# A change to a kernel

A Trainium2 kernel in raw Bass. Each change is traced through the code before it is run; then its result is given, and at the end why.

## The inputs

From the reference program:

~~~python
kernel_name = 'mk_seq_preln_d2_jaxref_r4_d866c9'
~~~

The reference program's inputs, by name, type and shape:

~~~text
L0_attn_x: float32 [16, 512, 256]
L0_attn_w_qkv: float32 [256, 768]
L0_attn_b_qkv: float32 [768]
L0_attn_w_out: float32 [256, 256]
L0_attn_b_out: float32 [256]
L0_ffn_U1: float32 [256, 64]
L0_ffn_V1: float32 [64, 1024]
L0_ffn_b1: float32 [1024]
L0_ffn_U2: float32 [1024, 64]
L0_ffn_V2: float32 [64, 256]
L0_ffn_b2: float32 [256]
L1_attn_Wqkv: float32 [16, 48]
L1_attn_bqkv: float32 [48]
L1_attn_Wr: float32 [256, 256]
L1_attn_br: float32 [256]
L1_ffn_w_up: float32 [1024, 256]
L1_ffn_w_down: float32 [256, 1024]
~~~

## The kernel

This version passes the check below. Parts that the changes do not touch are left out, as marked.

~~~python
from contextlib import ExitStack
import numpy as np
import concourse.bass as bass
from concourse import mybir
F32 = mybir.dt.float32
BF16 = mybir.dt.bfloat16
ALU = mybir.AluOpType
ACT = mybir.ActivationFunctionType
AX_X = mybir.AxisListType.X
P = 128
Q_PARTS = (0, 0, 1, 0, 2, 1)
K_PARTS = (0, 1, 0, 2, 0, 1)
MASK_SCORE = -1.0e9
MASK_DENOM = -1.0e18
MASK_DROP = -1.0e30
F_IDENT, F_TRI, F_ONES, F_NORM, F_COUNT = 0, 128, 256, 384, 416
F_COLS = 420
B_IDENT, B_DENOM, B_SCORE, B_MAX1 = 0, 128, 256, 384
# ... lines 19 to 29 left out
    row, col = i[:, None], i[None, :]
# ... lines 31 to 38 left out
    def wait_ge(self, sem, value):
        name = sem.name
        if value > self.passed.get(name, 0):
            self.e.wait_ge(sem, value)
            self.passed[name] = value
# ... lines 44 to 47 left out
        self.nc, self.B, self.L, self.D = nc, B, L, D
        self.T = L // P
        sb = lambda n, s, d=F32: ctx.enter_context(nc.sbuf_tensor(n, s, d))
        self.x = sb("x", [P, B * self.T, D])
        self.cf = sb("const_f_sb", [P, F_COLS])
# ... lines 53 to 59 left out
        self.ident = self.cf[:, F_IDENT:F_IDENT + P]
        self.ones = self.cf[:, F_ONES:F_ONES + P]
# ... lines 62 to 85 left out
def turn_blocks(e, bank, src_of, pair, ident):
    for tt in range(2):
        for c in range(2):
            i = e.transpose(bank[:, c * 256 + tt * P:c * 256 + (tt + 1) * P],
                            src_of(2 * pair + tt)[:, c * P:(c + 1) * P], ident)
    return i
H, HD = 16, 16
HALF = 8
GROUP = 4
STACK = 6 * HD
# ... lines 96 to 99 left out
    for pair in range(2):
# ... lines 101 to 107 left out
N_UNITS = len(UNITS)
PAIR_UNITS = N_UNITS // 2
HALF_UNITS = 2 * N_UNITS
WHERE = {(h, ib): (u, off) for u, segs in enumerate(UNITS) for h, ib, off in segs}
ATTEND = ((3,), (2,), (1, 0))
BACK_LAG = 6
TURN_SLOT = 3
S_BUFS, INV_BUFS, PROB_BUFS = 10, 6, 13
M_BUFS = 3
# ... lines 117 to 120 left out
def m_col(h, ib):
    return (h % 2) * 4 + ib
# ... lines 123 to 126 left out
def product(e, net, n, bank, qs, ks, rows, mask, stacks=2):
    g, u = divmod(n, N_UNITS)
    s = (g // 2) % stacks
    for k, (h, ib, off) in enumerate(UNITS[u]):
        w, hh = (ib + 1) * P, (g % 2) * GROUP + h
        i = e.matmul(bank[:, off:off + w], qs[0:rows, s, hh, ib * P:(ib + 1) * P],
                     ks[0:rows, s, hh, 0:w], start=(k == 0), stop=mask is None, skip_group_check=True)
        if mask is not None:
            i = e.matmul(bank[:, off + w - P:off + w], net.ident_b, net.mask(mask),
                         start=False, stop=True, skip_group_check=True)
    return i
def attend(e, g, part, o_bank, values_ones, prob, bufs=PROB_BUFS, stacks=2):
    vs, base = (g // 2) % stacks, g * N_UNITS
    for ib in ATTEND[part]:
        for jb in range(ib + 1):
            for h in range(GROUP):
                u, off = WHERE[h, ib]
# ... lines 144 to 148 left out
class AttentionWeights:
    def __init__(self, net, ctx, kind, args):
        self.net, self.kind, self.args = net, kind, args
        sb = lambda n, s: ctx.enter_context(net.nc.sbuf_tensor(f"{kind}_{n}", s, F32))
        D = net.D
        ratio = kind == "ratio"
        self.w_in = sb("w_in", [P, 2, 3 * D] if ratio else [P, 3, P])
        self.bias_qk = sb("bias_qk", [P, 4 if ratio else 2])
        self.bias_v = sb("bias_v", [P, D])
# ... lines 158 to 162 left out
    def zero(self, q):
        q.e.memset(self.w_in[:, :, :], 0.0).then_inc(self.zeroed)
    def load(self, q):
        a, D = self.args, self.net.D
        if self.kind == "ratio":
            q.e.dma_start(self.w_in[:, :, :], a["w_in"].rearrange("(c p) n -> p c n", p=P)).then_inc(self.sem, 16)
# ... lines 169 to 175 left out
                q.e.dma_start(self.w_in[r, :, r], a["w_in"].rearrange("e (k d) -> e k d", k=3)).then_inc(self.sem, 16)
# ... lines 177 to 185 left out
    net.x_loaded = [ctx.enter_context(nc.semaphore(f"x{b}_loaded")) for b in range(net.B)]
# ... lines 187 to 213 left out
def ratio_prep(b, what):
    order = ["x0", "x1"] + [f"{k}{m}" for m in range(2) for k in ("q", "k", "n", "va", "vb")]
    return len(order) * b + order.index(what) + 1
def ratio_group_at(n, groups):
    g, at = divmod(n - RATIO_GROUP, N_UNITS)
    return g if at == 0 and 0 <= g < groups else None
def ratio_row_at(n, rows):
    for step, at in enumerate(RATIO_ROW):
        b, off = divmod(n - at, 2 * HALF_UNITS)
# ... lines 223 to 226 left out
    half, at = divmod(n, HALF_UNITS)
# ... lines 228 to 231 left out
def ratio_part_at(n, slots, rows):
    for part, at in enumerate(slots):
        b, off = divmod(n - at, 2 * HALF_UNITS)
# ... lines 235 to 237 left out
def ratio_post_uses(total):
    order = []
# ... lines 240 to 247 left out
def ratio_shared_uses(total):
    halves = total // HALF_UNITS
    order = [("prep", ratio_prep(0, what)) for what in ("x0", "x1", "q0", "k0", "n0", "va0", "vb0")]
# ... lines 251 to 261 left out
        b, at = ratio_row_at(n, halves // 2)
# ... lines 263 to 265 left out
def ratio_attention(net, w, x_dram):
    nc, B, L, D, T = net.nc, net.B, net.L, net.D, net.T
    halves, total = 2 * B, 2 * B * HALF_UNITS
    post = ratio_post_uses(total)
    uses = ratio_shared_uses(total)
    use_at = {use: i for i, use in enumerate(uses)}
    with ExitStack() as ctx:
        s = semaphores(nc, ctx, "ratio", RATIO_SEMS)
        sb = lambda n, sh, d=F32: ctx.enter_context(nc.sbuf_tensor(f"ratio_{n}", sh, d))
        qs = sb("q_stack", [P, 2, HALF, L], BF16)
        ks = sb("k_stack", [P, 2, HALF, L], BF16)
        xnT = sb("xn_T", [P, 2, L])
        xn = sb("xn", [P, 2, D])
        parts = sb("parts", [P, 2, 3, L], BF16)
        rest = sb("rest", [P, L])
        n_rest = sb("norm_rest", [64, L])
        values_ones = sb("v_ones", [P, 2, T, HALF, 32])
        prob = sb("prob", [P, PROB_BUFS, L])
        o_group = sb("o_group", [P, L])
        o_tok = sb("o_tok", [P, T, D])
        oT = sb("o_T", [P, 2, L // 2])
        rec = sb("rec_den", [P, T, GROUP])
        mx = sb("max_cols", [P, M_BUFS, 8])
# ... lines 289 to 296 left out
        shared_banks, dot_banks, exp_banks, o_bank = (bk[0], bk[6], bk[7]), bk[1:3], bk[3:5], bk[5]
# ... lines 298 to 308 left out
        sides = "qk"
        gathered = lambda half: (s[f"gathered{half % 2}"], 16 * (14 * (half // 2 + 1) - 2 * (half % 2 == 0)))
        def pe(q):
# ... lines 312 to 338 left out
            def values(half, pair):
                b, m = divmod(half, 2)
                use = ratio_prep(b, f"v{'ab'[pair]}{m}")
                q.wait_ge(s["prep_read"], use - 1)
                q.wait_ge(*left("prep", use))
                for tt in range(2):
                    t = 2 * pair + tt
                    for c in range(2):
                        i = e.matmul(shared("prep", use)[:, tt * P:(tt + 1) * P], xnT[:, c, t * P:(t + 1) * P],
                                     w.w_in[:, c, 2 * D + m * P:2 * D + (m + 1) * P], start=(c == 0), stop=(c == 1))
                i.then_inc(s["prep_filled"])
# ... lines 350 to 355 left out
            def dots(n):
# ... lines 357 to 360 left out
            def turn(n):
                bank = exp_banks[n % 2]
# ... lines 363 to 434 left out
        def act(q):
# ... lines 436 to 465 left out
            def split(half, side):
                b, m = divmod(half, 2)
                bias = w.bias_qk[:, 2 * side + m:2 * side + m + 1]
                q.wait_ge(w.sem, w.loaded)
                q.wait_ge(s["prep_filled"], ratio_prep(b, f"{sides[side]}{m}"))
                q.wait_ge(s[f"parts_{sides[side]}"], 48 * half)
                filled = prepared(b, f"{sides[side]}{m}")
                e.activation(parts[:, side, 0, :], filled[:, :], ACT.Identity, bias=bias).then_inc(s["hi"])
                q.wait_ge(s["prep_filled"], ratio_prep(b - 1, f"n{m}") if b else 0)
                e.activation(sq[:, side, :], filled[:, :], ACT.Square, bias=bias).then_inc(s["squares"])
# ... lines 476 to 517 left out
        def dve(q):
# ... lines 519 to 529 left out
            def split(half, side):
                m, at = half % 2, 2 * half + side
                q.wait_ge(s["squares"], at + 1)
                q.wait_ge(s["lo"], at)
                e.scalar_tensor_tensor(out=rest[:, :], in0=prepared(half // 2, f"{sides[side]}{m}")[:, :], scalar=w.bias_qk[:, 2 * side + m:2 * side + m + 1],
                                       in1=parts[:, side, 0, :], op0=ALU.add, op1=ALU.subtract).then_inc(s["prep_read"])
                q.wait_ge(s["prep_read"], ratio_prep(half // 2, f"{sides[side]}{m}"))
                q.wait_ge(s[f"parts_{sides[side]}"], 48 * half)
                e.tensor_copy(parts[:, side, 1, :], rest[:, :]).then_inc(s["mid"])
# ... lines 539 to 541 left out
                e.tensor_tensor(n_rest[:, :], prepared(half // 2, f"n{half % 2}")[0:64, :], n_parts[:, 0, :], ALU.subtract).then_inc(s["prep_read"])
# ... lines 543 to 546 left out
            def values(half, pair):
                b, m = divmod(half, 2)
                by_head = lambda a: a.rearrange("p (h d) -> p h d", h=HALF)
                q.wait_ge(w.sem, w.loaded)
                q.wait_ge(s["v_ones"], 1)
                use = ratio_prep(b, f"v{'ab'[pair]}{m}")
                q.wait_ge(s["prep_filled"], use)
                q.wait_ge(s["attended"], 3 * (2 * half - 2))
                for tt in range(2):
                    i = e.tensor_tensor(values_ones[:, half % 2, 2 * pair + tt, :, 0:HD], by_head(shared("prep", use)[:, tt * P:(tt + 1) * P]),
                                        by_head(w.bias_v[:, m * P:(m + 1) * P]), ALU.add)
                i.then_inc(s["prep_read"])
# ... lines 559 to 565 left out
            def maxima(n):
# ... lines 567 to 575 left out
            def finish_group(g):
                b, gb = divmod(g, 4)
# ... lines 578 to 588 left out
            def add_row(b, pair):
# ... lines 590 to 592 left out
                e.tensor_tensor(xs, shared("projected", b, pair)[:, :].rearrange("p (t d) -> p t d", t=2), xs, ALU.add).then_inc(s["post_read"])
# ... lines 594 to 603 left out
            ones = lambda stack: stack[STACK:P, :, :, :].rearrange("p s h t -> p (s h t)").bitcast(F32)
# ... lines 605 to 608 left out
            e.memset(ones(qs), TWO_ONES).then_inc(s["q_ones"])
# ... lines 610 to 616 left out
            for n in range(total + 2 * HALF_UNITS):
# ... lines 618 to 635 left out
                if b is not None:
                    q.wait_ge(s["post_read"], post["projected", b, pair])
                    net.pair_stats(q, b, pair, net.stats_out, s["out_stats"], s["out_aggr"])
        def pool(q):
            e = q.e
            def split(half, side):
                q.wait_ge(s["mid"], 2 * half + side + 1)
                e.tensor_tensor(parts[:, side, 2, :], rest[:, :], parts[:, side, 1, :], ALU.subtract).then_inc(s["lo"])
# ... lines 644 to 646 left out
            def less(n):
                pair = n // PAIR_UNITS
                q.wait_ge(s["maxima"], n + 1)
# ... lines 650 to 659 left out
            ones = lambda stack: stack[STACK:P, :, :, :].rearrange("p s h t -> p (s h t)").bitcast(F32)
            e.memset(ones(ks), TWO_ONES).then_inc(s["k_ones"])
            q.wait_ge(s["k_ones"], 1)
            e.memset(values_ones[:, :, :, :, HD:32], 1.0).then_inc(s["v_ones"])
# ... lines 664 to 666 left out
            for n in range(total + 2 * HALF_UNITS):
# ... lines 668 to 673 left out
                if b is not None:
# ... lines 675 to 677 left out
                    e.tensor_tensor(xs, xs, w.bias_o[:, :], ALU.add).then_inc(s["x_bias"])
        def sp(q):
            e = q.e
            def send_parts(half, side):
# ... lines 682 to 685 left out
                for part in range(3):
                    e.dma_start(part_dram[side][half % 2][part].rearrange("d h t -> h d t"),
                                parts[:, side, part, :]).then_inc(s[f"parts_{sides[side]}"], 16)
            def send_norms(half, side):
# ... lines 690 to 693 left out
                e.dma_start(norm_dram[side][half % 2].rearrange("r h t -> h r t"),
                            n_parts[32 * side:32 * side + HALF, :, :]).then_inc(s[f"norms_{sides[side]}"], 16)
            def gather_parts(half, side, heads, sem):
                st = half % 2
                q.wait_ge(s[f"parts_{sides[side]}"], 48 * (half + 1))
                q.wait_ge(s["dots"], (half - 1) * HALF_UNITS)
# ... lines 700 to 747 left out
            @block.tensor
            def _(e):
                pe(Seq(e))
ZEROED_LAG = 18
FOLD_PROBS = 12
# ... lines 753 to 764 stand in the diff
def row_at(n, rows):
    for step, at in enumerate(ROW_STEPS):
        b, off = divmod(n - at, 2 * HALF_UNITS)
        if off == 0 and 0 <= b < rows:
            return b, step
    return None, None
def bias_at(n, rows):
    for t in range(4):
        b, off = divmod(n - BIAS_FROM - t, 2 * HALF_UNITS)
# ... lines 774 to 776 left out
def out_stats_at(n, rows):
    for pair, at in enumerate(OUT_STATS):
        b, off = divmod(n - at, 2 * HALF_UNITS)
        if off == 0 and 0 <= b < rows:
            return b, pair
    return None, None
# ... lines 783 to 789 stand in the diff
        b, at = row_at(n, total // HALF_UNITS // 2)
        if b is not None:
            order.append((("turned", "projected")[at % 2], b, at // 2))
# ... lines 793 to 806 stand in the diff
            order.append(("x", half // 2 + 1, Z_TURN_AT.index(at)))
        if half + 2 < halves and at in Z_SPLIT_AT:
            order.append(("qk"[Z_SPLIT_AT.index(at)], half + 2))
        if half + 1 < halves and at == Z_SUFFIX_AT:
            order.append(("s", half + 1))
    return {use: i + 1 for i, use in enumerate(order)}
def zeroed_attention(net, w):
    nc, B, L, D, T = net.nc, net.B, net.L, net.D, net.T
    halves, total = 2 * B, 2 * B * HALF_UNITS
    post = fold_uses(total)
    prep = zeroed_prep_uses(B)
    with ExitStack() as ctx:
        s = semaphores(nc, ctx, "zeroed", ZEROED_SEMS)
        sb = lambda n, sh, d=F32: ctx.enter_context(nc.sbuf_tensor(f"zeroed_{n}", sh, d))
        qs = sb("q_stack", [P, STACKS, HALF, L], BF16)
        ks = sb("k_stack", [P, STACKS, HALF, L], BF16)
        xnT = sb("xn_T", [P, 2, L])
        xn = sb("xn", [P, 2, D])
        parts = sb("parts", [P, 2, 3, L], BF16)
        rest = sb("rest", [P, L])
# ... lines 827 to 833 stand in the diff
        neg = sb("neg_max", [P, FOLDS, 8])
        m_rest = sb("m_rest", [P, 8])
# ... lines 836 to 841 stand in the diff
        part_dram = [[nc.dram_tensor(f"zeroed_parts_{c}{i}", [3, HD, HALF, L], BF16, kind="Internal").ap() for i in range(2)]
                     for c in "qk"]
        bk = net.banks
        dot_banks, exp_banks, o_bank, prep_bank, post_bank = bk[0:3], bk[3:5], bk[5], bk[6], bk[7]
        sides = "qk"
        gathered = lambda half: (s[f"gathered{half % STACKS}"], 16 * 12 * (half // STACKS + 1))
        folded = lambda pair: (s[f"m_folded{pair % 4}"], 16 * (pair // 4 + 1))
        by_head = lambda a: a.rearrange("p (h d) -> p h d", h=HALF)
        def pe(q):
            e = q.e
            def turn_x(b, pair):
                q.wait_ge(s["xn"], 2 * b + pair + 1)
                q.wait_ge(s["prep_read"], prep["x", b, pair] - 1)
                turn_blocks(e, prep_bank, lambda t: xn[:, t % 2, :], pair, net.ident).then_inc(s["prep_filled"])
            def project(half, side):
# ... lines 857 to 884 stand in the diff
                q.wait_ge(*folded(pair))
                q.wait_ge(s["prob"], n - 1)
                first = True
                for h, ib, off in UNITS[u]:
                    wd, hh = (ib + 1) * P, (g % 2) * GROUP + h
                    for jb in range(ib + 1):
                        i = e.matmul(bank[:, off + jb * P:off + (jb + 1) * P], ks[0:STACK + FOLD_ROWS, st, hh, jb * P:(jb + 1) * P],
# ... lines 892 to 894 left out
            def turn_maxima(pair):
                q.wait_ge(s["m_lo"], pair + 1)
                q.wait_ge(s["post_read"], post["maxima", pair] - 1)
                e.transpose(post_bank[:, 0:P // 2].bitcast(BF16), m_parts[:, pair % TURNED, :], net.ident_b).then_inc(s["post_filled"])
            def turn_group(g):
                q.wait_ge(s["o_group"], g + 1)
                q.wait_ge(s["post_read"], post["group", g] - 1)
                for t in range(T):
                    i = e.transpose(post_bank[:, t * P:(t + 1) * P], o_group[:, t * P:(t + 1) * P], net.ident)
                i.then_inc(s["post_filled"])
# ... lines 905 to 911 stand in the diff
                    for c in range(2):
                        i = e.matmul(post_bank[:, tt * D:(tt + 1) * D], oT[:, c, tt * P:(tt + 1) * P],
# ... lines 914 to 921 stand in the diff
                    turn_x(half // 2 + 1, Z_TURN_AT.index(at))
                if half + 2 < halves and at in Z_SPLIT_AT:
                    project(half + 2, Z_SPLIT_AT.index(at))
                if half + 1 < halves and at == Z_SUFFIX_AT:
                    suffix_sums(half + 1)
            turn_x(0, 0)
# ... lines 928 to 935 stand in the diff
                if n < total:
# ... lines 937 to 943 stand in the diff
                    turn_group(g)
                b, step = row_at(n, B)
                if b is not None:
                    (project_row if step % 2 else turn_row)(b, step // 2)
                if 0 <= n - ZEROED_LAG < total:
                    shift(n - ZEROED_LAG)
# ... lines 950 to 956 stand in the diff
            e = q.e
            def root(b):
                cols = slice(b * T, (b + 1) * T)
                e.activation(net.rstd[:, cols], net.mean_var[:, cols, 1], ACT.Ln, bias=net.eps_ln[:, :]).then_inc(s["log_var"])
                q.wait_ge(s["log_var"], b + 1)
                e.activation(net.rstd[:, cols], net.rstd[:, cols], ACT.Exp, scale=-0.5).then_inc(s["rstd"])
            def keep_x(b, pair):
                q.wait_ge(s["prep_filled"], prep["x", b, pair])
                e.activation(xnT[:, :, pair * 256:(pair + 1) * 256],
                             prep_bank[:, :].rearrange("p (c t) -> p c t", c=2), ACT.Copy).then_inc(s["prep_read"])
            def split(half, side):
                q.wait_ge(w.sem, w.loaded)
# ... lines 969 to 974 stand in the diff
                e.activation(suffix[:, half % STACKS, :, :], prep_bank[:, :].rearrange("p (t d) -> p t d", t=T),
                             ACT.Copy).then_inc(s["prep_read"])
            def masked_weight(pair):
                ms = pair % FOLDS
                q.wait_ge(s["m_neg"], pair + 1)
                q.wait_ge(s["masked_part"], (pair - FOLDS) // 2 + 1)
# ... lines 981 to 987 left out
            def keep_maxima(pair):
                q.wait_ge(s["post_filled"], post["maxima", pair])
                q.wait_ge(*folded(pair - TURNED))
                e.activation(mT[:, pair % TURNED, :], post_bank[0:8 * FOLD_ROWS, 0:P // 2].bitcast(BF16), ACT.Copy).then_inc(s["post_read"])
            def fold(pair):
# ... lines 993 to 995 left out
                q.wait_ge(s["post_read"], post["maxima", pair])
                q.wait_ge(s["shifted"], (pair + 1 - 4 * STACKS) * PAIR_UNITS)
                if pair >= 4:
                    q.wait_ge(s["shifted"], (pair - 4) * PAIR_UNITS + 1)
                e.dma_start(qs[STACK:STACK + FOLD_ROWS, half % STACKS, 2 * at:2 * at + 2, :],
                            mT[:, pair % TURNED, :]).then_inc(folded(pair)[0], 16)
            def keep_group(g):
                q.wait_ge(s["attended"], 3 * g + 3)
                if g:
                    q.wait_ge(s["post_filled"], post["group", g - 1])
                e.activation(o_group[:, :], o_bank[:, :], ACT.Copy).then_inc(s["o_group"])
            def keep_row(b, pair):
                q.wait_ge(s["post_filled"], post["turned", b, pair])
                e.activation(oT[:, :, :], post_bank[:, :].rearrange("p (c t) -> p c t", c=2), ACT.Copy).then_inc(s["post_read"])
            def prepare(half, at):
                if half % 2 == 0 and half + 2 < halves:
                    if at == Z_ROOT_AT:
                        root(half // 2 + 1)
                    if at in Z_TURN_AT:
# ... lines 1015 to 1022 stand in the diff
            root(0)
# ... lines 1024 to 1038 stand in the diff
                b, step = row_at(n, B)
                if b is not None and step % 2 == 0:
                    keep_row(b, step // 2)
                if 0 <= n - ZEROED_LAG < total:
                    exponential(n - ZEROED_LAG)
                g, part = divmod(n - ZEROED_LAG - ATTEND_LAG, N_UNITS)
                if 0 <= g < total // N_UNITS and part == len(ATTEND) - 1:
                    keep_group(g)
        def dve(q):
            e = q.e
            def normal(b, pair):
                q.wait_ge(s["rstd"], b + 1)
                q.wait_ge(s["prep_filled"], prep["x", b, 0] if pair else prep["x", b - 1, 1] if b else 0)
                for tt in range(2):
                    t = b * T + 2 * pair + tt
                    i = e.tensor_scalar(xn[:, tt, :], net.x[:, t, :], net.mean_var[:, t, 0:1],
                                        net.rstd[:, t:t + 1], ALU.subtract, ALU.mult)
                i.then_inc(s["xn"])
            def split(half, side):
                at = 2 * half + side
                q.wait_ge(s["hi"], at + 1)
# ... lines 1060 to 1090 stand in the diff
                q.wait_ge(s["o_tok"], g)
                e.tensor_tensor(rec[:, :, :], view[:, :, :, HD], cnt, ALU.add).then_inc(s["den_sum"])
                e.tensor_tensor(sums, view[:, :, :, 0:HD], sums, ALU.add).then_inc(s["post_read"])
                q.wait_ge(s["den_sum"], g + 1)
# ... lines 1095 to 1102 stand in the diff
                q.wait_ge(s["post_filled"], post["projected", b, pair])
# ... lines 1104 to 1111 stand in the diff
                    if at in Z_XN_AT:
                        normal(half // 2 + 1, Z_XN_AT.index(at))
                if half + 2 < halves and at in Z_SPLIT_AT:
                    split(half + 2, Z_SPLIT_AT.index(at))
            normal(0, 0)
# ... lines 1117 to 1124 stand in the diff
                pair, i = divmod(n, PAIR_UNITS)
                if n < total:
                    maxima(n)
                if half < halves:
                    prepare(half, at)
                g = group_at(n, total // N_UNITS)
# ... lines 1131 to 1135 left out
                b, half_row = out_stats_at(n, B)
                if b is not None:
                    q.wait_ge(s["post_read"], post["projected", b, half_row])
                    net.pair_stats(q, b, half_row, net.stats_out, s["out_stats"], s["out_aggr"])
        def pool(q):
            e = q.e
# ... lines 1142 to 1147 stand in the diff
                q.wait_ge(s["o_tok"], g - 1)
                for k in range(2):
                    c = c_masked[:, (2 * g + k) % FOLDS, :].rearrange("p (h t) -> p t h", h=2)
                    sums = suffix[:, g // 2 % STACKS, :, (g % 2) * 64 + k * 32:(g % 2) * 64 + (k + 1) * 32]
                    e.tensor_tensor(num[:, g % 2, :, 2 * k:2 * k + 2, :], sums.rearrange("p t (h d) -> p t h d", h=2),
                                    c.unsqueeze(3).to_broadcast([P, T, 2, HD]), ALU.mult)
# ... lines 1154 to 1156 left out
            def split_maxima(pair):
                ms = pair % FOLDS
                part = lambda k: m_parts[:, pair % TURNED, 8 * k:8 * k + 8]
                q.wait_ge(s["maxima"], (pair + 1) * PAIR_UNITS)
                q.wait_ge(s["c_masked"], pair - FOLDS + 1)
                e.tensor_scalar(neg[:, ms, :], mx[:, ms, :], 0.0, -1.0, ALU.max, ALU.mult).then_inc(s["m_neg"])
                q.wait_ge(s["m_neg"], pair + 1)
                if pair >= TURNED:
                    q.wait_ge(s["post_filled"], post["maxima", pair - TURNED])
# ... lines 1166 to 1172 left out
                q.wait_ge(s["m_mid"], pair + 1)
                e.tensor_tensor(part(2), m_rest[:, :], part(1), ALU.subtract).then_inc(s["m_lo"])
            def keep(n):
                units = UNITS[n % N_UNITS]
                to = prob[:, n % FOLD_PROBS, :].rearrange("p (k t) -> p k t", k=T)
                diagonal = to[:, 1::2, :] if len({ib for _, ib, _ in units}) < len(units) else to[:, T - len(units):T, :]
# ... lines 1179 to 1194 stand in the diff
                if i == 1 and 0 < pair <= total // PAIR_UNITS:
                    split_maxima(pair - 1)
                if half < halves:
                    prepare(half, at)
                b, t = bias_at(n, B)
                if b is not None:
# ... lines 1201 to 1203 left out
                    e.tensor_tensor(xs, xs, w.bias_o[:, :], ALU.add).then_inc(s["x_bias"])
# ... lines 1205 to 1209 left out
        def sp(q):
            e = q.e
            def send_parts(half, side):
# ... lines 1213 to 1216 left out
                for part in range(3):
                    e.dma_start(part_dram[side][half % 2][part].rearrange("d h t -> h d t"),
                                parts[:, side, part, :]).then_inc(s[f"parts_{sides[side]}"], 16)
            def gather(half, heads, sem):
                st, dst = half % 2, half % STACKS
                for c in sides:
                    q.wait_ge(s[f"parts_{c}"], 48 * (half + 1))
                q.wait_ge(s["dots"], (half + 1 - STACKS) * HALF_UNITS)
                q.wait_ge(s["shifted"], (half + 1 - STACKS) * HALF_UNITS)
# ... lines 1226 to 1261 left out
        self.net, self.args = net, args
        sb = lambda n, s: ctx.enter_context(net.nc.sbuf_tensor(f"ternary_{n}", s, BF16))
        self.up = sb("w_up_T", [P, 2, F])
        self.down = sb("w_down_T", [P, FC, net.D])
def lowrank_feed_forward(net, args, ternary, zeroed):
    nc, B, L, D, T = net.nc, net.B, net.L, net.D, net.T
# ... lines 1268 to 1273 left out
    order = [(0, "xa"), (0, "xb"), (0, "rank")]
    for n in range(n_slots):
        b, f = divmod(n, FC)
        for what, at in PREP_AT.items():
# ... lines 1278 to 1284 left out
    prep = {use: i + 1 for i, use in enumerate(order)}
    post = lambda b, pair: 2 * b + pair + 1
    with ExitStack() as ctx:
        sb = lambda n, s, d=F32: ctx.enter_context(nc.sbuf_tensor(n, s, d))
        sems = semaphores(nc, ctx, "lowrank", """std scale xn prep_filled prep_read weights x_bias up gelu down
# ... lines 1290 to 1293 left out
        xnT = sb("lowrank_xn_T", [P, 2, 2, L])
# ... lines 1295 to 1309 left out
        h_banks, prep_bank, post_bank, down_banks = bk[0:4], bk[4], bk[5], bk[6:8]
        loaded = 16 * 9
        turns = [(0, row, col) for col in range(2) for row in range(0, 8, 2)] + [(1, 0, col) for col in range(8)]
        def pe(q):
            e = q.e
            def turn_x(b, pair):
                q.wait_ge(s["xn"], 2 * b + pair + 1)
                q.wait_ge(s["prep_read"], prep[b, ("xa", "xb")[pair]] - 1)
                turn_blocks(e, prep_bank, lambda t: xn[:, t, :], pair, net.ident).then_inc(s["prep_filled"])
            def rank(b):
                q.wait_ge(s["weights"], loaded)
                q.wait_ge(s["prep_read"], prep[b, "rank"] - 1)
                for c in range(2):
                    i = e.matmul(prep_bank[:, :], u1[:, c, :], xnT[:, b % 2, c, :], start=(c == 0), stop=(c == 1))
                i.then_inc(s["prep_filled"])
# ... lines 1325 to 1331 left out
            def quantise(step):
                if step in (5, 10):
                    k = step // 10
                    q.wait_ge(s["w_abs_row"], k + 1)
                    q.wait_ge(s["prep_read"], prep["sum", k] - 1)
                    e.matmul(prep_bank[:, 0:1], net.ones, w_th[:, k, 0:1], start=True, stop=True).then_inc(s["prep_filled"])
                if W_FIRST <= step < W_FIRST + TURNS:
                    k, row, col = turns[step - W_FIRST]
                    q.wait_ge(s["w_t"], k + 1)
                    q.wait_ge(s["prep_read"], prep["turn", step - W_FIRST] - 1)
# ... lines 1342 to 1345 left out
                    i.then_inc(s["prep_filled"])
            def up(n):
                b, f = divmod(n, FC)
                q.wait_ge(s["prep_read"], prep[b, "rank"])
# ... lines 1350 to 1387 left out
        def act(q):
            e = q.e
            e.activation(scale[:, :], net.mean_var[:, :, 1], ACT.Sqrt, bias=net.eps_ln[:, :]).then_inc(s["std"])
            for n in range(n_slots):
# ... lines 1392 to 1395 left out
                e.activation(hidden[:, n % H_BUFS, :], h_banks[n % 4][:, :], ACT.Gelu_apprx_tanh,
                             bias=b1[:, f:f + 1]).then_inc(s["gelu"])
# ... lines 1398 to 1403 left out
        def dve(q):
# ... lines 1405 to 1422 left out
                e.tensor_copy(rank_in[:, b % 2, :], prep_bank[:, :]).then_inc(s["prep_read"])
# ... lines 1424 to 1445 left out
                    e.tensor_scalar(w_th[:, k, 1:2], prep_bank[:, 0:1], 1.0 / (F * D), 0.5, ALU.mult, ALU.mult).then_inc(s["prep_read"])
# ... lines 1447 to 1452 left out
            def add(b, pair):
# ... lines 1454 to 1479 left out
        def pool(q):
            e = q.e
            def bias(b):
# ... lines 1483 to 1539 left out
def ternary_feed_forward(net, ternary, result):
    nc, B, L, D, T = net.nc, net.B, net.L, net.D, net.T
    n_slots = B * FC
    with ExitStack() as ctx:
        sb = lambda n, s, d=F32: ctx.enter_context(nc.sbuf_tensor(f"ternary_{n}", s, d))
# ... lines 1545 to 1555 left out
        total = sb("square_sum", [P, 2, L])
        hs = sb("h_scale", [P, 2, T])
        bk = net.banks
        h_banks, prep_bank, down_banks = bk[0:3], bk[3], bk[4:8]
        summed = lambda n: (n // FC) * (FC - 1) + n % FC
        def pe(q):
# ... lines 1562 to 1577 left out
            def down(n):
# ... lines 1579 to 1582 left out
                for t in range(T):
                    for part in range(3):
                        i = e.matmul(banks[t // 2][:, (t % 2) * D:(t % 2 + 1) * D],
                                     h_parts[:, n % H_BUFS, part, t * P:(t + 1) * P], ternary.down[:, f, :],
                                     start=(f == 0 and t % 2 == 0 and part == 0), stop=(f == FC - 1 and part == 2),
                                     skip_group_check=True)
# ... lines 1589 to 1762 left out
def two_layer_kernel(nc, a, out):
    B, L, D = a["L0_attn_x"].shape
    with ExitStack() as ctx:
        net = Net(nc, ctx, B, L, D)
# ... lines 1767 to 1791 left out
    shape = arrays["L0_attn_x"].shape
# ... lines 1793 to 1796 left out
~~~

## The check

Each version is built for the chip and then run in the instruction-level simulator with its race detector on. The run must end, and the outputs must be finite and agree with the reference within bounds. A version can fail by a data race, a semaphore race, a deadlock, NaN or inf, wrong values, a read of memory that it has not written, or a refusal by the build. The simulator fills memory that was never written with NaN and refuses most reads of bytes that still belong to an earlier tile. The race detector takes semaphore waits and drains, with what follows from them, as order. Queue order serves between TensorE's matmuls and transposes, except in the row-tile case below; on another engine it does not order a compute instruction's write after an earlier compute instruction's read, whatever the distance. It also counts as data races, when nothing orders them, two engines on one PSUM bank and 32-partition quadrant, reads included; two matmuls from different row tiles of one tiling mode into one bank and quadrant; and two Pool instructions in which different Q7 cores both read or both write the same 16 partitions, the cores being counted from each operand's start partition. A wait on an engine's compute instruction covers its earlier compute instructions. Most reads of SBUF or PSUM bytes last written under another tensor's name are refused, padding included.

## Change 1, to the kernel above

~~~diff
--- before.py
+++ after.py
@@ -753,12 +753,15 @@
 ATTEND_LAG = 11
 STACKS, FOLDS, TURNED = 3, 8, 3
 FOLD_ROWS = 3
-Z_ROOT_AT, Z_XN_AT, Z_TURN_AT, Z_VALUES_AT, Z_SPLIT_AT, Z_SUFFIX_AT = 1, (5, 8), (8, 11), (0, 3), (13, 16), 19
-GROUPS_FROM, ROW_STEPS = ZEROED_LAG + ATTEND_LAG + 6, (67, 70, 72, 77)
+Z_ROOT_AT, Z_XN_AT, Z_TURN_AT, Z_VALUES_AT, Z_SPLIT_AT, Z_MID_AT, Z_SUFFIX_AT = 1, (5, 8), (8, 11), 0, (13, 16), (15, 18), 19
+GROUPS_FROM, ROW_STEPS = ZEROED_LAG + ATTEND_LAG + 7, (71, 81, 91, 101)
 Z_SECOND_AT = (2, 5)
+Z_SECOND_MID_AT = (4, 7)
+Z_TAILS_AT = 4
 BIAS_FROM = 57
-OUT_STATS = (72, 79)
-KEEP_SLOT = 4
+OUT_STATS = (84, 104)
+TURN_MAX_SLOT = 4
+FOLD_SLOT = 1
 def group_at(n, groups):
     g, at = divmod(n - GROUPS_FROM, N_UNITS)
     return g if at == 0 and 0 <= g < groups else None
@@ -783,7 +786,7 @@
 def fold_uses(total):
     order = []
     for n in range(total + 4 * HALF_UNITS):
-        if n % PAIR_UNITS == TURN_SLOT and 0 < n // PAIR_UNITS <= total // PAIR_UNITS:
+        if n % PAIR_UNITS == TURN_MAX_SLOT and 0 < n // PAIR_UNITS <= total // PAIR_UNITS:
             order.append(("maxima", n // PAIR_UNITS - 1))
         if group_at(n, total // N_UNITS) is not None:
             order.append(("group", group_at(n, total // N_UNITS)))
@@ -793,14 +796,15 @@
     return {use: i + 1 for i, use in enumerate(order)}
 ZEROED_SEMS = """out_stats out_aggr log_var rstd xn prep_filled prep_read hi mid lo
     parts_q parts_k gathered_first gathered0 gathered1 gathered2 v_ones k_ones dots maxima m_zero m_neg c_masked m_hi m_rest m_mid m_lo
+    drop_zero dropped tails
     m_folded0 m_folded1 m_folded2 m_folded3 post_filled post_read shifted prob kept attended o_group masked_part den_sum rec_den o_tok x_bias"""
 def zeroed_prep_uses(B):
     halves = 2 * B
-    order = [("x", 0, 0), ("x", 0, 1), ("q", 0), ("k", 0), ("v", 0, 0), ("v", 0, 1), ("s", 0)]
+    order = [("x", 0, 0), ("x", 0, 1), ("q", 0), ("k", 0), ("v", 0), ("s", 0)]
     for n in range(halves * HALF_UNITS):
         half, at = divmod(n, HALF_UNITS)
-        if half + 1 < halves and at in Z_VALUES_AT:
-            order.append(("v", half + 1, Z_VALUES_AT.index(at)))
+        if half + 1 < halves and at == Z_VALUES_AT:
+            order.append(("v", half + 1))
         if half == 0 and at in Z_SECOND_AT:
             order.append(("qk"[Z_SECOND_AT.index(at)], 1))
         if half % 2 == 0 and half + 2 < halves and at in Z_TURN_AT:
@@ -827,7 +831,7 @@
         values_ones = sb("v_ones", [P, STACKS, T, HALF, 32])
         prob = sb("prob", [P, FOLD_PROBS, L])
         o_group = sb("o_group", [P, L])
-        o_tok = sb("o_tok", [P, T, D])
+        o_tok = sb("o_tok", [P, 2, T, D])
         oT = sb("o_T", [P, 2, L // 2])
         rec = sb("rec_den", [P, T, GROUP])
         mx = sb("max_cols", [P, FOLDS, 8])
@@ -836,6 +840,9 @@
         m_parts = sb("m_parts", [P, TURNED, P], BF16)
         mT = sb("m_T", [8 * FOLD_ROWS, TURNED, P], BF16)
         suffix = sb("v_suffix", [P, STACKS, T, P])
+        tails = sb("v_tails", [P, 2, HALF, HD])
+        drop = sb("drop", [P, L])
+        unused = sb("unused", [P, 2, L], BF16)
         c_masked = sb("c_masked", [P, FOLDS, 8])
         num = sb("numer", [P, 2, T, GROUP, HD])
         c_cnt = sb("c_count", [P, 2, T, GROUP])
@@ -857,28 +864,28 @@
                 q.wait_ge(w.sem, w.loaded)
                 q.wait_ge(s["prep_read"], prep[sides[side], half] - 1)
                 e.matmul(prep_bank[:, :], w.w_in[:, side, :], xnT[:, half % 2, :], start=True, stop=True).then_inc(s["prep_filled"])
-            def values(half, pair):
-                q.wait_ge(s["prep_read"], prep["v", half, pair] - 1)
-                for tt in range(2):
-                    t = 2 * pair + tt
-                    i = e.matmul(prep_bank[:, tt * P:(tt + 1) * P], xnT[:, half % 2, t * P:(t + 1) * P], w.w_in[:, 2, :],
+            def values(half):
+                q.wait_ge(s["prep_read"], prep["v", half] - 1)
+                for t in range(T):
+                    i = e.matmul(prep_bank[:, t * P:(t + 1) * P], xnT[:, half % 2, t * P:(t + 1) * P], w.w_in[:, 2, :],
                                  start=True, stop=True)
                 i.then_inc(s["prep_filled"])
             def suffix_sums(half):
-                q.wait_ge(s["prep_read"], prep["v", half, 1])
+                vs = half % STACKS
+                blocks = prep_bank[:, :].rearrange("p (t h d) -> p t h d", t=T, h=HALF)
+                q.wait_ge(s["prep_read"], prep["v", half])
+                q.wait_ge(s["tails"], 2 * half + 2)
                 q.wait_ge(s["prep_read"], prep["s", half] - 1)
-                for ib in range(T):
-                    for jb in range(ib, T):
-                        upper = net.cf[:, F_TRI:F_TRI + P] if jb == ib else net.ones
-                        i = e.matmul(by_head(prep_bank[:, ib * P:(ib + 1) * P]), upper, values_ones[:, half % STACKS, jb, :, 0:HD],
-                                     start=(jb == ib), stop=(jb == T - 1))
-                i.then_inc(s["prep_filled"])
+                e.matmul(blocks, net.cf[:, F_TRI:F_TRI + P], values_ones[:, vs, :, :, 0:HD], start=True, stop=False, skip_group_check=True)
+                e.matmul(blocks[:, 0:2, :, :], net.ones, tails[:, :, :, :], start=False, stop=False, skip_group_check=True)
+                e.matmul(blocks[:, 2, :, :], net.ones, values_ones[:, vs, T - 1, :, 0:HD], start=False, stop=True,
+                         skip_group_check=True).then_inc(s["prep_filled"])
             def dots(n):
                 q.wait_ge(s["gathered_first"], 16 * 12)
                 if n >= N_UNITS:
                     q.wait_ge(*gathered(n // HALF_UNITS))
                 q.wait_ge(s["maxima"], n - 2)
-                product(e, net, n, dot_banks[n % 3], qs, ks, STACK, B_MAX1, STACKS).then_inc(s["dots"])
+                product(e, net, n, dot_banks[n % 3], qs, ks, STACK, None, STACKS).then_inc(s["dots"])
             def shift(n):
                 g, u = divmod(n, N_UNITS)
                 pair, bank, st = n // PAIR_UNITS, exp_banks[n % 2], (g // 2) % STACKS
@@ -905,7 +912,7 @@
             def turn_row(b, pair):
                 q.wait_ge(s["o_tok"], 4 * b + 4)
                 q.wait_ge(s["post_read"], post["turned", b, pair] - 1)
-                turn_blocks(e, post_bank, lambda t: o_tok[:, t, :], pair, net.ident).then_inc(s["post_filled"])
+                turn_blocks(e, post_bank, lambda t: o_tok[:, b % 2, t, :], pair, net.ident).then_inc(s["post_filled"])
             def project_row(b, pair):
                 q.wait_ge(s["post_read"], post["projected", b, pair] - 1)
                 for tt in range(2):
@@ -914,8 +921,8 @@
                                      w.w_o[:, c, :], start=(c == 0), stop=(c == 1))
                 i.then_inc(s["post_filled"])
             def prepare(half, at):
-                if half + 1 < halves and at in Z_VALUES_AT:
-                    values(half + 1, Z_VALUES_AT.index(at))
+                if half + 1 < halves and at == Z_VALUES_AT:
+                    values(half + 1)
                 if half == 0 and at in Z_SECOND_AT:
                     project(1, Z_SECOND_AT.index(at))
                 if half % 2 == 0 and half + 2 < halves and at in Z_TURN_AT:
@@ -928,8 +935,7 @@
             turn_x(0, 1)
             project(0, 0)
             project(0, 1)
-            values(0, 0)
-            values(0, 1)
+            values(0)
             suffix_sums(0)
             for n in range(total + 4 * HALF_UNITS):
                 half, at = divmod(n, HALF_UNITS)
@@ -937,7 +943,7 @@
                     dots(n)
                 if half < halves:
                     prepare(half, at)
-                if n % PAIR_UNITS == TURN_SLOT and 0 < n // PAIR_UNITS <= total // PAIR_UNITS:
+                if n % PAIR_UNITS == TURN_MAX_SLOT and 0 < n // PAIR_UNITS <= total // PAIR_UNITS:
                     turn_maxima(n // PAIR_UNITS - 1)
                 g = group_at(n, total // N_UNITS)
                 if g is not None:
@@ -950,7 +956,7 @@
                 g, part = divmod(n - ZEROED_LAG - ATTEND_LAG, N_UNITS)
                 if 0 <= g < total // N_UNITS and part < len(ATTEND):
                     q.wait_ge(s["kept"], (g + 1) * N_UNITS)
-                    q.wait_ge(s["prep_read"], prep["v", g // 2, 1])
+                    q.wait_ge(s["prep_read"], prep["v", g // 2])
                     q.wait_ge(s["o_group"], g)
                     attend(e, g, part, o_bank, values_ones, prob, FOLD_PROBS, STACKS).then_inc(s["attended"])
         def act(q):
@@ -969,6 +975,9 @@
                 q.wait_ge(s["prep_filled"], prep[sides[side], half])
                 q.wait_ge(s[f"parts_{sides[side]}"], 48 * half)
                 e.activation(parts[:, side, 0, :], prep_bank[:, :], ACT.Identity, bias=w.bias_qk[:, side:side + 1]).then_inc(s["hi"])
+            def second_part(half, side):
+                q.wait_ge(s["prep_read"], prep[sides[side], half])
+                e.activation(parts[:, side, 1, :], rest[:, :], ACT.Copy).then_inc(s["mid"])
             def keep_suffix(half):
                 q.wait_ge(s["prep_filled"], prep["s", half])
                 q.wait_ge(s["masked_part"], 2 * (half - STACKS) + 2)
@@ -1015,8 +1024,12 @@
                         keep_x(half // 2 + 1, Z_TURN_AT.index(at))
                 if half == 0 and at in Z_SECOND_AT:
                     split(1, Z_SECOND_AT.index(at))
+                if half == 0 and at in Z_SECOND_MID_AT:
+                    second_part(1, Z_SECOND_MID_AT.index(at))
                 if half + 2 < halves and at in Z_SPLIT_AT:
                     split(half + 2, Z_SPLIT_AT.index(at))
+                if half + 2 < halves and at in Z_MID_AT:
+                    second_part(half + 2, Z_MID_AT.index(at))
                 if half + 1 < halves and at == Z_SUFFIX_AT:
                     keep_suffix(half + 1)
             e.preload_act_table_set("natural_log_exp_and_others")
@@ -1024,15 +1037,17 @@
             keep_x(0, 0)
             keep_x(0, 1)
             split(0, 0)
+            second_part(0, 0)
             split(0, 1)
+            second_part(0, 1)
             keep_suffix(0)
             for n in range(total + 4 * HALF_UNITS):
                 half, at = divmod(n, HALF_UNITS)
                 if n % PAIR_UNITS == 2 and 0 < n // PAIR_UNITS <= total // PAIR_UNITS:
                     masked_weight(n // PAIR_UNITS - 1)
-                if n % PAIR_UNITS == KEEP_SLOT and 0 < n // PAIR_UNITS <= total // PAIR_UNITS:
-                    keep_maxima(n // PAIR_UNITS - 1)
                 if n % PAIR_UNITS == 0 and 0 < n // PAIR_UNITS - 1 <= total // PAIR_UNITS:
+                    keep_maxima(n // PAIR_UNITS - 2)
+                if n % PAIR_UNITS == FOLD_SLOT and 0 < n // PAIR_UNITS - 1 <= total // PAIR_UNITS:
                     fold(n // PAIR_UNITS - 2)
                 if half < halves:
                     prepare(half, at)
@@ -1060,31 +1075,31 @@
                 q.wait_ge(s["lo"], at)
                 e.scalar_tensor_tensor(out=rest[:, :], in0=prep_bank[:, :], scalar=w.bias_qk[:, side:side + 1],
                                        in1=parts[:, side, 0, :], op0=ALU.add, op1=ALU.subtract).then_inc(s["prep_read"])
-                q.wait_ge(s["prep_read"], prep[sides[side], half])
-                q.wait_ge(s[f"parts_{sides[side]}"], 48 * half)
-                e.tensor_copy(parts[:, side, 1, :], rest[:, :]).then_inc(s["mid"])
-            def values(half, pair):
+            def values(half):
                 m = half % 2
+                bias = by_head(w.bias_v[:, m * P:(m + 1) * P])
                 q.wait_ge(w.sem, w.loaded)
                 q.wait_ge(s["v_ones"], 1)
-                q.wait_ge(s["prep_filled"], prep["v", half, pair])
+                q.wait_ge(s["prep_filled"], prep["v", half])
                 q.wait_ge(s["attended"], 3 * 2 * (half - STACKS + 1))
-                for tt in range(2):
-                    i = e.tensor_tensor(values_ones[:, half % STACKS, 2 * pair + tt, :, 0:HD], by_head(prep_bank[:, tt * P:(tt + 1) * P]),
-                                        by_head(w.bias_v[:, m * P:(m + 1) * P]), ALU.add)
-                i.then_inc(s["prep_read"])
+                q.wait_ge(s["prep_filled"], prep["s", half - STACKS] if half >= STACKS else 0)
+                e.tensor_tensor(values_ones[:, half % STACKS, :, :, 0:HD], prep_bank[:, :].rearrange("p (t h d) -> p t h d", t=T, h=HALF),
+                                bias.unsqueeze(1).to_broadcast([P, T, HALF, HD]), ALU.add).then_inc(s["prep_read"])
             def maxima(n):
                 pair, bank = n // PAIR_UNITS, dot_banks[n % 3]
                 q.wait_ge(s["dots"], n + 1)
                 q.wait_ge(s["m_neg"], pair - FOLDS + 1)
+                q.wait_ge(s["dropped"], 1)
+                q.wait_ge(s["maxima"], n - 1)
                 for h, ib, off in UNITS[n % N_UNITS]:
-                    c = m_col(h, ib)
-                    i = e.tensor_reduce(mx[:, pair % FOLDS, c:c + 1], bank[:, off:off + (ib + 1) * P], AX_X, ALU.max)
+                    c, at = m_col(h, ib), slice(off, off + (ib + 1) * P)
+                    i = e.tensor_tensor_reduce(unused[:, n % 2, at], bank[:, at], drop[:, L - (ib + 1) * P:L], 1.0, 0.0, ALU.add, ALU.max,
+                                               mx[:, pair % FOLDS, c:c + 1])
                 i.then_inc(s["maxima"])
             def finish_group(g):
                 b, gb = divmod(g, 4)
                 view = post_bank[:, :].rearrange("p (t h c) -> p t h c", t=T, h=GROUP)
-                out = o_tok[:, :, gb * 64:(gb + 1) * 64].rearrange("p t (h d) -> p t h d", h=GROUP)
+                out = o_tok[:, b % 2, :, gb * 64:(gb + 1) * 64].rearrange("p t (h d) -> p t h d", h=GROUP)
                 sums, cnt = num[:, g % 2, :, :, :], c_cnt[:, g % 2, :, :]
                 q.wait_ge(s["post_filled"], post["group", g])
                 q.wait_ge(s["masked_part"], g + 1)
@@ -1095,8 +1110,8 @@
                 e.reciprocal(rec[:, :, :], rec[:, :, :]).then_inc(s["rec_den"])
                 q.wait_ge(s["rec_den"], g + 1)
                 q.wait_ge(s["post_read"], post["group", g])
-                if b:
-                    q.wait_ge(s["post_filled"], post["turned", b - 1, 1])
+                if b > 1:
+                    q.wait_ge(s["post_filled"], post["turned", b - 2, 1])
                 e.tensor_tensor(out, sums, rec[:, :, :].unsqueeze(3).to_broadcast([P, T, GROUP, HD]), ALU.mult).then_inc(s["o_tok"])
             def add_row(b, pair):
                 xs = net.x[:, b * T + 2 * pair:b * T + 2 * pair + 2, :]
@@ -1104,8 +1119,8 @@
                 q.wait_ge(s["x_bias"], T * (b + 1))
                 e.tensor_tensor(xs, post_bank[:, :].rearrange("p (t d) -> p t d", t=2), xs, ALU.add).then_inc(s["post_read"])
             def prepare(half, at):
-                if half + 1 < halves and at in Z_VALUES_AT:
-                    values(half + 1, Z_VALUES_AT.index(at))
+                if half + 1 < halves and at == Z_VALUES_AT:
+                    values(half + 1)
                 if half == 0 and at in Z_SECOND_AT:
                     split(1, Z_SECOND_AT.index(at))
                 if half % 2 == 0 and half + 2 < halves:
@@ -1117,8 +1132,7 @@
             normal(0, 1)
             split(0, 0)
             split(0, 1)
-            values(0, 0)
-            values(0, 1)
+            values(0)
             e.memset(ks[STACK:P, :, :, :].rearrange("p s h t -> p (s h t)").bitcast(F32), TWO_ONES).then_inc(s["k_ones"])
             for n in range(total + 4 * HALF_UNITS):
                 half, at = divmod(n, HALF_UNITS)
@@ -1142,6 +1156,13 @@
             def split(half, side):
                 q.wait_ge(s["mid"], 2 * half + side + 1)
                 e.tensor_tensor(parts[:, side, 2, :], rest[:, :], parts[:, side, 1, :], ALU.subtract).then_inc(s["lo"])
+            def add_tails(half):
+                vs = half % STACKS
+                q.wait_ge(s["prep_read"], prep["v", half])
+                q.wait_ge(s["prep_filled"], prep["s", half - 1] if half else 0)
+                e.tensor_tensor(tails[:, 1, :, :], values_ones[:, vs, 2, :, 0:HD], values_ones[:, vs, 3, :, 0:HD], ALU.add).then_inc(s["tails"])
+                q.wait_ge(s["tails"], 2 * half + 1)
+                e.tensor_tensor(tails[:, 0, :, :], values_ones[:, vs, 1, :, 0:HD], tails[:, 1, :, :], ALU.add).then_inc(s["tails"])
             def masked_part(g):
                 q.wait_ge(s["c_masked"], 2 * g + 2)
                 q.wait_ge(s["prep_read"], prep["s", g // 2])
@@ -1179,16 +1200,22 @@
                 q.wait_ge(s["prob"], n + 1)
                 e.affine_select(diagonal, diagonal, [[0, 2]][:len(units) - 1] + [[1, P]], ALU.is_gt, zero, 0, -1).then_inc(s["kept"])
             def prepare(half, at):
-                if half == 0 and at in Z_SECOND_AT:
-                    split(1, Z_SECOND_AT.index(at))
-                if half + 2 < halves and at in Z_SPLIT_AT:
-                    split(half + 2, Z_SPLIT_AT.index(at))
-            zero = e.to_reg(0.0)
+                if half == 0 and at in Z_SECOND_MID_AT:
+                    split(1, Z_SECOND_MID_AT.index(at))
+                if half + 2 < halves and at in Z_MID_AT:
+                    split(half + 2, Z_MID_AT.index(at))
+                if half + 1 < halves and at == Z_TAILS_AT:
+                    add_tails(half + 1)
+            zero, low = e.to_reg(0.0), e.to_reg(MASK_DROP)
             e.memset(values_ones[:, :, :, :, HD:32], 1.0).then_inc(s["v_ones"])
             q.wait_ge(s["v_ones"], 1)
             e.memset(m_parts[:, :, :], 0.0).then_inc(s["m_zero"])
             split(0, 0)
             split(0, 1)
+            add_tails(0)
+            e.memset(drop[:, :], 0.0).then_inc(s["drop_zero"])
+            q.wait_ge(s["drop_zero"], 1)
+            e.affine_select(drop[:, L - P:L], drop[:, L - P:L], [[-1, P]], ALU.is_gt, low, 0, 1).then_inc(s["dropped"])
             for n in range(total + 4 * HALF_UNITS):
                 half, at = divmod(n, HALF_UNITS)
                 pair, i = divmod(n, PAIR_UNITS)
~~~

### Trace

1. The hunks, in order.
- Constants: `Z_VALUES_AT` becomes 0, `Z_MID_AT`, `Z_SECOND_MID_AT` and `Z_TAILS_AT` are new, `GROUPS_FROM` becomes 36, `ROW_STEPS` (71, 81, 91, 101), `OUT_STATS` (84, 104). `KEEP_SLOT` gives way to `TURN_MAX_SLOT` 4 and `FOLD_SLOT` 1.
- `fold_uses`: maxima slot 4. Semaphores: `drop_zero`, `dropped`, `tails`. `zeroed_prep_uses`: one "v" use per half.
- Buffers: `o_tok` doubled; `tails`, `drop`, `unused` added.
- PE: `values` fills all four blocks, `suffix_sums` becomes three matmuls, `dots` loses its mask, `turn_row` picks `b % 2`.
- ACT: `second_part` writes `parts[:, side, 1]`; `keep_maxima` and `fold` move.
- DVE: `split` loses its copy, `values` is one instruction, `maxima` uses `tensor_tensor_reduce`, `finish_group` uses two `o_tok` slots.
- Pool: `add_tails`, later split slots, construction of `drop`.

2. Unit counts. Four heads with widths 128 to 512 make 5120 columns, which fill ten 512-column banks. So `N_UNITS` is 10, `PAIR_UNITS` 5 and `HALF_UNITS` 20, which agrees with slots up to 19.

3. Is the new mask the right triangle? `affine_select(drop..., [[-1, P]], ALU.is_gt, low, 0, 1)` keeps where p - col > 0. On `keep`, with keys on partitions, the test is col - p > 0, so a query keeps strictly earlier keys. Both say key < query. `drop[:, L - (ib + 1) * P:L]` ends at the diagonal block, as the segment does. Row 0 has everything dropped, but Pool then applies `0.0, -1.0, ALU.max, ALU.mult`, so an initial 0.0 or a -1e30 both give 0. Masked denominators use `keep`, which is unchanged.

4. Are the operands of `tensor_tensor_reduce` legal? One input is in PSUM and one is in SBUF; the Trainium skill says VectorE may take at most one tensor input from PSUM. The output is bf16 in SBUF, where -1e30 is finite, and the accumulator column `mx` is fp32. `unused` is written and never read. Even a rounded maximum would be the same stabiliser in all later terms.

5. Who orders `unused` and `drop`? Slot `n % 2` was last written by unit n-2; `q.wait_ge(s["maxima"], n - 1)` covers it. For n=0 and 1 no writer precedes. `drop` is zeroed, waited on by `drop_zero`, selected in place, then `dropped` gates DVE. `mx` reuse still waits on `m_neg`. Closed.

6. `product` with mask None: first segment start=True, the second start=False onto cleared bits of disjoint columns, which overwrites. The bank is wholly filled. `qs[0:96]` and `ks[0:96]` do not meet the fold rows from 96.

7. Are the suffix sums equal? Before: block ib received TRI times v[ib] plus ones times every later block. Now TRI covers all four blocks (512 fp32, one bank); `tails[0]` = v1+v2+v3 and `tails[1]` = v2+v3 go to blocks 0 and 1; block 2 receives v3; block 3 nothing. Equal. The first matmul clears and sets all bits, so the later two add.

8. Who orders `tails`? PE waits on `tails` 2*half+2 and on `prep_read` of v. Pool's first add waits on `prep_filled` of s half-1, which follows PE's wait on both earlier adds; so the earlier Pool read of `tails[:, 1]` is finished too. The second add waits on 2*half+1. Half 0: no predecessor. Closed.

9. Does overwriting `values_ones` meet an old reader? `values(3)` waits on `attended` 6 (groups 0 and 1) and on `prep_filled` of s 0. That PE completion follows `tails` 2, hence Pool's reads. All three readers are covered.

10. Can `values(half+1)` at slot 0 deadlock? It waits on `attended` 6*(half-1), whose last part is at PE iteration 10*(2*half-3)+29+2 = 20*half+1. DVE has issued `maxima(20*half)` first. PE at 20*half+1 needs maxima up to 20*half-1. A `project_row` may stand there (40b+81); it needs the maxima turn of 40b+79 read, which ACT does first in 40b+80. The attended units were shifted by iteration 20*half-3. No cycle back to DVE.

11. Split chain. The removed DVE lines carried waits on `prep_read` and on `parts_*` 48*half. `second_part` waits on `prep_read` itself; ACT already passed `parts_*` 48*half in `split` of the same half and side. `rest` is rewritten after `lo` reaches at, which follows Pool's read and, through `mid`, ACT's read. Slots run 13 (hi, rest), 15 (mid, lo), 16 (hi, rest), 18. DVE at 16 needs Pool at 15, which needs ACT at 15, which needs DVE at 13. Half 1 runs at 2, 4, 5, 7, before half 2 at 13. Prologue: ACT alternates split and second part, Pool runs both splits before `add_tails(0)`, and DVE's `values(0)` needs only `v_ones`, incremented earlier. No cycle.

12. Post bank order. Maxima at n%5 = 4, groups at n%10 = 6, rows at n%10 = 1; no iteration holds two. Maxima turned at 5p+9 are kept by ACT at 5p+10, before the next use at 5p+11 or 5p+14. Fold is at 5p+11, against the first shift at 5p+18. `fold_uses` enumerates the same slots. Each fill waits on use-1, so increments from ACT and DVE are serial.

13. `o_tok` slots: group 4b+3 finishes at 40b+66, turns at 71 and 91, while group 4(b+1) writes the other slot at 76. The slot's next user, b+2, waits on `turned` (b, 1). `oT` is refilled at 91 after the projection at 81. The last row is at 40B+61 and the last stats at 40B+64, inside total+80.

14. Prep bank: v 0, second 2 and 5, x 8 and 11, splits 13 and 16, s 19; enumeration and PE order agree. `xnT` is rewritten at 8, after PE's values at 0, ordered by `prep_filled`.

15. AP shapes: `values` output, bias broadcast and bank all have [P, 4, 8, 16], three free dims. New Pool instructions start at partition 0, so each core keeps its own partitions.

16. Space grows by 4096+1024+2048+2048 = 9216 bytes per partition; several allocations are left out, so no total can be formed. `e.to_reg(MASK_DROP)` follows the form of `e.to_reg(0.0)`; the builder's treatment of a nonzero float is not printed. Neither gives a finding.

17. Forecast: no fault was found. The riskiest new access is DVE's overwrite of `values_ones` against Pool's `add_tails` and PE's suffix sums; `q.wait_ge(s["prep_filled"], prep["s", half - STACKS] if half >= STACKS else 0)` closes it. What remains open is space and the builder's view of the new instruction. A pass is expected.

Verdict before the run: it passes the check (chance of passing: 81 in 100).

### Result

The version passed the check. It also gave the right result on a Trainium2 chip.

## Why change 1 passed

A near version failed with a data race:

~~~text
RaceCondition: Single-core race (core 0)
WRITE(zeroed_unused) without proper synchronization with prior op WRITE(zeroed_unused) which is DVE instruction #3798, but this WRITE is only synchronized with DVE instructions through #3796.
Prior Instruction I-32473 : DVE TENSOR_TENSOR_REDUCE_ADD_MAX wait:S[zeroed_dropped]>=1 out=[dt.float32@zeroed_unused_set:[[512, 128], [1, 512]], dt.float32@zeroed_max_cols_set+3:[[64, 128], [1, 1]]] in=[dt.float32@bank0_set:[[512, 128], [1, 512]], dt.float32@zeroed_drop_set:[[512, 128], [1, 512]], 0, 1] isa_opcode=174 verify=True op_name=TENSOR_TENSOR_REDUCE_ADD_MAX rd1_en=True subdim=0 shape=CustomDveShape.TTSS imm2=0.0 row=2 perf_max=0 stateful=False 
[cut]
~~~

From that version to this one:

~~~diff
--- before.py
+++ after.py
@@ -843,5 +843,5 @@
         tails = sb("v_tails", [P, 2, HALF, HD])
         drop = sb("drop", [P, L])
-        unused = sb("unused", [P, L])
+        unused = sb("unused", [P, 2, L], BF16)
         c_masked = sb("c_masked", [P, FOLDS, 8])
         num = sb("numer", [P, 2, T, GROUP, HD])
@@ -1091,7 +1091,8 @@
                 q.wait_ge(s["m_neg"], pair - FOLDS + 1)
                 q.wait_ge(s["dropped"], 1)
+                q.wait_ge(s["maxima"], n - 1)
                 for h, ib, off in UNITS[n % N_UNITS]:
                     c, at = m_col(h, ib), slice(off, off + (ib + 1) * P)
-                    i = e.tensor_tensor_reduce(unused[:, at], bank[:, at], drop[:, L - (ib + 1) * P:L], 1.0, 0.0, ALU.add, ALU.max,
+                    i = e.tensor_tensor_reduce(unused[:, n % 2, at], bank[:, at], drop[:, L - (ib + 1) * P:L], 1.0, 0.0, ALU.add, ALU.max,
                                                mx[:, pair % FOLDS, c:c + 1])
                 i.then_inc(s["maxima"])
~~~

The easiest place to break was `unused`, the output that `tensor_tensor_reduce` must write although nothing reads it. Every unit writes it, so on one DVE queue unit n overwrites columns an earlier unit wrote.

The near version had `unused[:, at]` in one slot and no wait on `maxima`. Its message reports a `WRITE(zeroed_unused)` against a prior `WRITE(zeroed_unused)`, DVE instruction #3798, with the later write synchronized only through #3796. The prior instruction covers 512 columns and `zeroed_max_cols` column 3, so it is likely unit 0. The later instruction is cut, so likely unit 1. The deciding rule comes from the check, and the message applies it: two overlapping DVE writes need a wait or an explicit drain between them, and queue order does not serve.

Here unit n writes `unused[:, n % 2, at]` after `q.wait_ge(s["maxima"], n - 1)`, which means units 0 to n-2 are done. That includes the last writer of the slot. Within a unit the `at` ranges are disjoint. Two slots leave one unit in flight. As BF16, 2 × 512 × 2 = 2048 bytes equals the former 512 × 4, so the second slot costs no space.

The Trainium skill warns of same-engine read-after-write on VectorE. Harm from the near version on a chip is not run.

The trace in hindsight. The forecast was right. Step 5 decided it: `maxima` n-1 covers unit n-2, the last writer of slot `n % 2`, which is the line the near version lacked. Step 17 instead ranked the `values_ones` overwrite as the riskiest access; that place also holds, by step 9.

Step 11 is false where it says "DVE's `values(0)` needs only `v_ones`": the code also waits on `w.sem` at `w.loaded` and on `prep_filled` at `prep["v", 0]`. No cycle follows.

Step 16 left space and the nonzero register value open because deciding lines were not printed; the build and the pass settle both. The result also settles the legality of the operands in step 4.

To carry over. When a reduction on VectorE gains a throwaway full-size output, treat that output as a real buffer: check that each reuse of its bytes waits on the completion of the earlier write, and that the slot count matches the wait.
